# A change to a kernel

A Trainium2 kernel in Tile. Each change is traced through the code before it is run; then its result is given, and at the end why.

## The inputs

From the reference program:

~~~python
kernel_name = 'mk_gnn_resnorm_d4_gnn_r8_2c6a7d'
~~~

The reference program's inputs, by name, type and shape:

~~~text
x: float32 [12500, 32]
src: int32 [400000]
dst: int32 [400000]
edge_attr_2: float32 [400000, 2]
edge_attr_3: float32 [400000, 3]
edge_attr_5: float32 [400000, 5]
edge_weight: float32 [400000]
edge_weight1: float32 [400000, 1]
L0_gnn_W: float32 [6, 8, 8]
L1_gnn_weight: float32 [4, 4, 32, 32]
L2_gnn_g: float32 [32, 96]
L2_gnn_mu: float32 [3, 2]
L2_gnn_sigma: float32 [3, 2]
L2_gnn_root: float32 [32, 32]
L2_gnn_bias: float32 [32]
L3_gnn_w1: float32 [1, 64]
L3_gnn_b1: float32 [64]
L3_gnn_w2: float32 [64, 384]
L3_gnn_b2: float32 [384]
~~~

## The kernel

This version passes the check below. Parts that the changes do not touch are left out, as marked.

~~~python
import math
from contextlib import ExitStack, nullcontext
import concourse.bass as bass
import concourse.tile as tile
from concourse import mybir
from concourse.bass import ds
from concourse.masks import make_identity
from concourse._compat import with_exitstack
F32 = mybir.dt.float32
I32 = mybir.dt.int32
AF = mybir.ActivationFunctionType
ALU = mybir.AluOpType
AX = mybir.AxisListType
DVE = mybir.EngineType.DVE
SP = mybir.EngineType.SP
PSUM = bass.MemoryType.PSUM
DRAM = bass.MemoryType.DRAM
P = 128
F = 32
T = 5
G = 25
W = 64
B = 5
Q = 4
BN = 16
S3 = 3
LAG = 2
V = 16
EPS_LN = 1e-5
COMBOS = [(0, 0, 0), (0, 1, 1), (1, 0, 1), (1, 1, 0), (1, 1, 1), (2, 1, 1)]
def split(n):
    p = max(d for d in range(1, P + 1) if n % d == 0)
    return p, n // p
@with_exitstack
def kernel_body(
    ctx: ExitStack,
    tc: tile.TileContext,
    x_in: bass.AP,
    src_t: bass.AP,
    dst_t: bass.AP,
    src_n: bass.AP,
    dst_n: bass.AP,
    sh_t: bass.AP,
    ea2_t: bass.AP,
    ew_n: bass.AP,
    w0: bass.AP,
    w1: bass.AP,
    l2_g: bass.AP,
    l2_mu: bass.AP,
    l2_sigma: bass.AP,
    l2_root: bass.AP,
    l2_bias: bass.AP,
    l3_w1: bass.AP,
    l3_b1: bass.AP,
    l3_w2: bass.AP,
    l3_b2: bass.AP,
    cg_rows: bass.AP,
    cg_coef: bass.AP,
    out: bass.AP,
):
    nc = tc.nc
    N = x_in.shape[0]
    NG = src_t.shape[0]
    GT = G * T
    NS = NG * G
    SE = T * P
    PB, NB = split(N)
    PQ, RQ = split(NS)
    const = ctx.enter_context(tc.tile_pool(name="const", bufs=1))
    dram = ctx.enter_context(tc.tile_pool(name="dram", bufs=1, space=DRAM))
    ident = const.tile([P, P], F32, name="ident")
    make_identity(nc, ident)
    iota_s = const.tile([P, W], F32, name="iota_s")
    nc.gpsimd.iota(
        iota_s, pattern=[[1, W]], base=0, channel_multiplier=0, allow_small_or_imprecise_dtypes=True
    )
    psc = ctx.enter_context(tc.tile_pool(name="psc", bufs=1, space=PSUM))
    consts = psc.tile([P, W + P], F32, name="consts")
    iota_w, before_p = consts[:, 0:W], consts[:, W : W + P]
    nc.vector.tensor_copy(iota_w, iota_s)
    past = const.tile([P, 1], F32, name="past")
    nc.gpsimd.iota(
        past, pattern=[[0, 1]], base=N, channel_multiplier=1, allow_small_or_imprecise_dtypes=True
    )
    before = const.tile([P, P], F32, name="before")
# ... lines 86 to 96 left out
    eps_ln = const.tile([P, 1], F32, name="eps_ln")
    nc.vector.memset(eps_ln, EPS_LN)
    nodes = ctx.enter_context(tc.tile_pool(name="nodes", bufs=1))
    x_cur = nodes.tile([PB, NB, F], F32, name="x_cur")
    src_c = nodes.tile([P, GT], I32, name="src_c")
    rel_c = nodes.tile([P, G, T], F32, name="rel_c")
    base_c = nodes.tile([1, G], I32, name="base_c")
    def from_rows(queue, out, in_):
        p = PB // 16 * 16
        queue.dma_start(out[:p], in_[:p])
        if p < PB:
            queue.dma_start(out[p:], in_[p:])
    layer0 = ctx.enter_context(ExitStack())
    acc0 = layer0.enter_context(tc.tile_pool(name="acc0", bufs=1)).tile([124, 2, N + W], F32, name="acc0")
    nc.vector.memset(acc0, 0.0)
    xgs0 = layer0.enter_context(tc.tile_pool(name="xgs0", bufs=3))
    base_i = const.tile([1, NS], I32, name="base_i")
    src_all = const.tile([P, NG, GT], I32, name="src_all")
    rel_all = const.tile([P, NG, GT], F32, name="rel_all")
    wins_i = const.tile([1, NG], I32, name="wins_i")
    wide_i = const.tile([1, 1], I32, name="wide_i")
    nc.sync.dma_start(src_all, src_t.rearrange("n p g -> p n g"))
    with tc.tile_pool(name="pre", bufs=1) as pre:
        low_d = dram.tile([NS], F32, name="low_d")
        win_d = dram.tile([NS], I32, name="win_d")
        low = pre.tile([PQ, RQ], F32, name="low")
        low_i = pre.tile([PQ, RQ], I32, name="low_i")
        high_i = pre.tile([PQ, RQ], I32, name="high_i")
        dst_v = dst_n.rearrange("(q r e) -> q r e", r=RQ, e=SE)
        d_i = pre.tile([PQ, RQ, SE], I32, name="d_i")
        from_rows(nc.sync, d_i, dst_v)
        nc.vector.tensor_reduce(low_i, d_i, AX.X, ALU.min)
        nc.vector.tensor_reduce(high_i, d_i, AX.X, ALU.max)
        nc.vector.tensor_copy(low, low_i)
        span = pre.tile([PQ, RQ], I32, name="span")
        nc.vector.tensor_tensor(span, high_i, low_i, ALU.subtract)
        win = pre.tile([PQ, RQ], I32, name="win")
# ... lines 134 to 139 left out
        base_bc = pre.tile([P, NS], F32, name="base_bc")
        nc.sync.dma_start(base_bc, low_row.to_broadcast([P, NS]))
        nc.vector.tensor_copy(base_i, base_bc[0:1, :])
        dst_all = pre.tile([P, NG, GT], I32, name="dst_all")
# ... lines 144 to 150 left out
        win_row = pre.tile([1, NG, G], I32, name="win_row")
        nc.sync.dma_start(win_row, win_d.rearrange("(a n g) -> a n g", a=1, g=G))
        win_f = pre.tile([1, NG], F32, name="win_f")
        nc.vector.tensor_reduce(win_f, win_row, AX.X, ALU.max)
        nc.vector.tensor_scalar(wins_i, win_f, 1.0, None, op0=ALU.max)
        wide = pre.tile([1, 1], F32, name="wide")
        nc.vector.tensor_reduce(wide, win_f, AX.X, ALU.max)
        nc.vector.tensor_scalar(wide_i, wide, 1.0, None, op0=ALU.min)
    NT = NG * GT
    NM = N // 2
    rel_d = dram.tile([NT * P], F32, name="rel_d")
    pair_d = dram.tile([NT], I32, name="pair_d")
    mw_d = dram.tile([NT], F32, name="mw_d")
    most_d = dram.tile([NG], F32, name="most_d")
    over_i = const.tile([1, 1], I32, name="over_i")
    more_i = const.tile([1, NG], I32, name="more_i")
    nid = const.tile([P, 2], F32, name="nid")
    pid = const.tile([P, 1], I32, name="pid")
    nc.gpsimd.iota(pid, pattern=[[0, 1]], base=0, channel_multiplier=1)
    nc.vector.tensor_scalar(pid, pid, 4, None, op0=ALU.logical_shift_right)
    for h in range(2):
        nc.vector.tensor_scalar(nid[:, h : h + 1], pid, 2.0, float(h), op0=ALU.mult, op1=ALU.add)
    wc0 = const.tile([P, 2, F], F32, name="wc0")
    wc1 = const.tile([Q * F, 16, F], F32, name="wc1")
    root = const.tile([Q * F, Q * F], F32, name="root")
# ... lines 176 to 179 left out
    wc2 = const.tile([96, F], F32, name="wc2")
    for k in range(3):
        nc.sync.dma_start(wc2[k * F : (k + 1) * F, :], l2_g[:, k * F : (k + 1) * F])
    bias_bc = const.tile([P, F], F32, name="bias_bc")
    nc.sync.dma_start(bias_bc, l2_bias.rearrange("(a o) -> a o", a=1).to_broadcast([P, F]))
    mu_bc = const.tile([P, 6], F32, name="mu_bc")
# ... lines 186 to 188 left out
    isg_bc = const.tile([P, 6], F32, name="isg_bc")
# ... lines 190 to 193 left out
    nc.vector.tensor_tensor(isg_bc, isg_bc, isg_bc, ALU.mult)
    nc.vector.tensor_scalar(isg_bc, isg_bc, 1e-15, None, op0=ALU.add)
    nc.vector.reciprocal(isg_bc, isg_bc)
    hw = const.tile([P, 1], F32, name="hw")
    hb = const.tile([P, 1], F32, name="hb")
    for h0 in (0, 64):
        nc.sync.dma_start(hw[h0 : h0 + 64], l3_w1.rearrange("a h -> h a"))
        nc.sync.dma_start(hb[h0 : h0 + 64], l3_b1.rearrange("(h a) -> h a", a=1))
    wr = const.tile([P, 3, 8, 16], F32, name="wr")
    b2r = const.tile([P, 3, 8, 16], F32, name="b2r")
    wc3 = const.tile([80, F], F32, name="wc3")
    wc3s = const.tile([P, F], F32, name="wc3s")
    nc.vector.memset(wc3, 0.0)
    nc.vector.memset(wc3s, 0.0)
    for f in range(3):
        nc.sync.dma_start(wc3[24 * f : 24 + 24 * f, 8:F], ident[0:24, 0:24])
    nc.sync.dma_start(wc3[72:80, 0:8], ident[0:8, 0:8])
    nc.vector.tensor_reduce(
        wc3s[:, 0:8], ident.rearrange("p (u j) -> p u j", j=16), AX.X, ALU.add
    )
    cent = const.tile([P, 4], F32, name="cent")
    for k in range(4):
        nc.vector.memset(cent[:, k : k + 1], -1.0 + 2.0 * k / 3.0)
    with (
        tc.tile_pool(name="wpre", bufs=1) as wpre,
        tc.tile_pool(name="wps", bufs=2, space=PSUM) as wps,
    ):
        rows = wpre.tile([8, 248], F32, name="rows")
        nc.sync.dma_start(rows, cg_rows)
        coef = wpre.tile([P, 2, 6, 3], F32, name="coef")
        nc.sync.dma_start(coef, cg_coef.rearrange("c p i k -> p c i k"))
        wm = wpre.tile([8, 6, 8], F32, name="wm")
        nc.sync.dma_start(wm, w0.rearrange("i m o -> m i o"))
        nc.vector.memset(wc0, 0.0)
        for c, n in ((0, 124), (1, 124)):
            pw = wps.tile([P, 6, 8], F32, name="pw")
            nc.tensor.matmul(
                pw[:n].rearrange("p i o -> p (i o)"),
                rows[:, c * 124 : c * 124 + n],
                wm.rearrange("m i o -> m (i o)"),
                start=True,
                stop=True,
            )
            we = wpre.tile([P, 6, 8], F32, name="we")
            nc.vector.tensor_copy(we[:n], pw[:n])
            for idx, (_, _, lo) in enumerate(COMBOS):
                for k in range(3 if lo else 1):
                    to = wc0[:n, c, 8 + k : F : 3] if lo else wc0[:n, c, 0:8]
                    nc.vector.scalar_tensor_tensor(
                        to, we[:n, idx, :], coef[:n, c, idx, k : k + 1], to, op0=ALU.mult, op1=ALU.add
                    )
        w2s = wpre.tile([P, 384], F32, name="w2s")
        b2s = wpre.tile([P, 384], F32, name="b2s")
# ... lines 247 to 251 left out
        ca = 0.5 / math.sqrt(math.pi)
        c0 = ca / math.sqrt(3.0)
        c1 = 1.0 / math.sqrt(8.0 * math.pi)
        c2 = 1.0 / math.sqrt(24.0 * math.pi)
        tmp = wpre.tile([P, 8, 8], F32, name="tmp")
        for w, r in ((w2s, wr), (b2s, b2r)):
            r00 = w[:, 0:64].rearrange("h (u v) -> h u v", v=8)
            r01 = w[:, 64:128].rearrange("h (u v) -> h u v", v=8)
# ... lines 260 to 263 left out
            nc.vector.scalar_tensor_tensor(
                r[:, 0, :, 8:16], r11[:, 0], n1 * c0, tmp, op0=ALU.mult, op1=ALU.add
            )
            nc.vector.tensor_scalar(tmp, r11[:, 2], -n1 * c2, None, op0=ALU.mult)
            nc.vector.tensor_scalar(r[:, 1, :, 0:8], r11[:, 1], n1 * c1, None, op0=ALU.mult)
            nc.vector.scalar_tensor_tensor(
                r[:, 1, :, 8:16], r11[:, 0], n1 * c0, tmp, op0=ALU.mult, op1=ALU.add
            )
            nc.vector.tensor_scalar(r[:, 2, :, 0:8], r00, n0 * ca, None, op0=ALU.mult)
            nc.vector.tensor_scalar(r[:, 2, :, 8:16], r01, n0 * ca, None, op0=ALU.mult)
    from_rows(nc.sync, x_cur, x_in.rearrange("(p c) f -> p c f", c=NB))
    x_dram = [x_in, None] + [dram.tile([N, F], F32, name=f"x{i}") for i in (2, 3)]
    hot_d = dram.tile([NS, P, T, W], F32, name="hot_d")
    fr_d = dram.tile([NG, P, GT * 9], F32, name="fr_d")
    basis_d = dram.tile([NG, 16, GT, P], F32, name="basis_d")
    y_d = dram.tile([NM + 8, 16, 2 * F], F32, name="y_d")
    sums = [dram.tile([N + P, F], F32, name=f"sums{t}") for t in range(T)]
    ZC = max(d for d in range(1, 513) if (N + P) * F // P % d == 0)
    def edge_pass(layer, pools, acc, prepare, product, chunks, xg_psum=False):
        io, work, ps_agg, ps_x, xgs = pools
        nch = len(chunks)
        rows = chunks[0][1] - chunks[0][0]
        def begin(i):
            rel = rel_all[:, i, :].rearrange("p (g t) -> p g t", t=T)
            return src_all[:, i, :], rel, base_i[:, i * G : (i + 1) * G], prepare(i, True)
        batch = [None]
        def gathered(s, begun):
            if not xg_psum:
                xg = work.tile([P, T, F], F32, name="xg", bufs=6)
            else:
                if s % B == 0:
                    batch[0] = xgs.tile([P, B, T, F], F32, name="xg", bufs=3)
                xg = batch[0][:, s % B]
            src = begun[0]
            for t in range(T):
                nc.gpsimd.indirect_dma_start(
                    out=xg[:, t, :],
                    out_offset=None,
                    in_=x_dram[layer],
                    in_offset=bass.IndirectOffsetOnAxis(
                        ap=src[:, s * T + t : s * T + t + 1], axis=0
                    ),
                )
            return xg
        def one_hot(i, s, begun, first):
            hot = work.tile([P, T, W], F32, name="hot", bufs=8 if layer == 0 else 4)
            kept = hot_d[ds(i * G + s, 1)].rearrange("a p t w -> (a p) t w")
            if first and layer == 3:
                nc.sync.dma_start(hot, kept)
                return hot
            nc.vector.tensor_tensor(
                hot,
                iota_w[:, None, :].to_broadcast([P, T, W]),
                begun[1][:, s, :, None].to_broadcast([P, T, W]),
                ALU.is_equal,
            )
            if first and layer == 0:
                nc.sync.dma_start(kept, hot)
            return hot
        if layer == 3:
            agg3 = ps_agg.tile([P, 2, W], F32, name="agg3")
            nc.vector.memset(agg3, 0.0)
        def aggregate3(msg_big, hot):
            msg, big = msg_big
            by_tile = big.rearrange("p (t o) u j -> p t o (u j)", o=4)
            for t in range(S3):
                nc.tensor.matmul(
                    agg3[:, 1, :], by_tile[:, t, 3, :], hot[:, t, :], start=(t == 0), stop=(t == S3 - 1)
                )
            for k, t in enumerate([*range(S3, T), *range(S3)]):
                n = 72 if t < S3 else 80
                nc.tensor.matmul(
                    agg3[:n, 0, :],
                    msg[:, t, 24 : 24 + n],
                    hot[:, t, :],
                    start=(k == 0),
                    stop=(k == T - 1),
                    skip_group_check=True,
                )
            return agg3
        def aggregate(prod, hot):
            if layer == 3:
                return aggregate3(prod, hot)
            agg = ps_agg.tile([rows, nch, W], F32, name="agg")
            for c, (a, b) in enumerate(chunks):
                for t in range(T):
                    nc.tensor.matmul(
                        agg[:, c, :],
                        prod[:, t, a:b],
                        hot[:, t, :],
                        start=(t == 0),
                        stop=(t == T - 1),
                    )
            return agg
        def add_up(s, begun, agg, adds):
            with tc.issue_after(adds[-1].ins) if adds else nullcontext():
                at = nc.values_load(
                    begun[2][0:1, s : s + 1],
                    engines=[DVE],
                    min_val=0,
                    max_val=N,
                    skip_runtime_bounds_check_because="a target's index or N, by the min below",
                )
            cols = acc[:, :, ds(at, W)]
            adds.append(nc.vector.tensor_tensor(cols, cols, agg, ALU.add))
        def run(groups, first=True):
            adds, sums = [], []
            for i, s, begun in groups:
                xg = gathered(s, begun)
                if xg_psum:
                    xp = ps_x.tile([P, T, F], F32, name="xp")
                    nc.scalar.copy(xp, xg)
                    xg = xp
                hot = one_hot(i, s, begun, first)
                prod, made = product(begun[3], i, s, xg)
                sums.append((s, begun, aggregate(prod, hot)))
                if len(sums) > LAG:
                    add_up(*sums.pop(0), adds)
                    tc.add_manual_dep(
# ... lines 383 to 386 left out
                        ),
                        reason="order of VectorE's work",
                    )
            for sum_ in sums:
                add_up(*sum_, adds)
        def run_ahead(groups, first=True):
            front, radial, multiply, reduce = product
            groups = iter(groups)
            adds = []
            def begin_group(g):
                if g is None:
                    return None
                i, s, begun = g
                hot = one_hot(i, s, begun, first)
                st = front(begun[3], i, s, gathered(s, begun))
                return g, hot, st, radial(st)
            ahead = begin_group(next(groups, None))
            last = None
            while ahead:
                (i, s, begun), hot, st, pr = ahead
                big = multiply(st, pr)
                ahead = begin_group(next(groups, None))
                red = reduce(st, big)
                if last:
                    add_up(*last, adds)
                last = s, begun, aggregate(red, hot)
            add_up(*last, adds)
        if isinstance(product, tuple):
            run = run_ahead
        def turns():
            begun = begin(0)
            for i in range(NG):
                now = begun
                for s in range(G):
                    if s == G // 2 and i + 1 < NG:
                        begun = begin(i + 1)
                    yield i, s, now
        run(turns())
        wide = nc.values_load(
            wide_i[0:1, 0:1],
            min_val=0,
            max_val=1,
            skip_runtime_bounds_check_because="0 or 1, by the min above",
        )
        with tc.If(wide > 0):
# ... lines 432 to 451 left out
    def by_rows(ps, sb, cols, name):
        px = ps.tile([Q * F, P], F32, name=f"px_{name}")
        nc.tensor.transpose(
            px[:, :PB], cols.rearrange("p c f -> p (c f)"), ident[:PB, :PB]
        )
        xT = sb.tile([Q * F, P], F32, name=f"xT_{name}")
        nc.scalar.copy(xT[:, :PB], px[:, :PB])
        return xT
    def node_pass(layer, acc=None, weights=None, own=None, more=None, bufs=2):
        with (
            tc.tile_pool(name=f"np{layer}", bufs=1) as npool,
            tc.tile_pool(name=f"npb{layer}", bufs=bufs) as nbp,
            tc.tile_pool(name=f"nps{layer}", bufs=2, space=PSUM) as nps,
            tc.tile_pool(name=f"npz{layer}", bufs=1, space=PSUM) as npz,
        ):
            if layer == 2:
                cnt = npool.tile([PB, NB, 1], F32, name="cnt")
# ... lines 469 to 474 left out
            for b0 in range(0, NB, BN):
# ... lines 476 to 478 left out
                z = nbp.tile([PB, BN, F], F32, name="z")[:, :n, :]
                if layer == 1:
                    for t in range(T):
                        part = nbp.tile([PB, BN, F], F32, name="part", bufs=2 * T)[:, :n, :]
# ... lines 483 to 489 left out
                else:
                    pz = npz.tile([PB, BN // Q, P], F32, name="pz")
                    for q in range(n // Q):
                        ps = nps.tile([P, P], F32, name="ps")
# ... lines 494 to 503 left out
                        sT = nbp.tile([P, P], F32, name="sT")
# ... lines 505 to 514 left out
                m = nbp.tile([PB, BN, 1], F32, name="m")[:, :n, :]
# ... lines 516 to 519 left out
                v = nbp.tile([PB, BN, 1], F32, name="v")[:, :n, :]
# ... lines 521 to 529 left out
    def layer_pools(es, layer, agg_bufs=3, x_bufs=2, xgs=None):
        io = es.enter_context(tc.tile_pool(name=f"io{layer}", bufs=2))
        work = es.enter_context(tc.tile_pool(name=f"work{layer}", bufs=2))
        ps_agg = es.enter_context(tc.tile_pool(name=f"agg{layer}", bufs=agg_bufs, space=PSUM))
        ps_x = es.enter_context(tc.tile_pool(name=f"xp{layer}", bufs=x_bufs, space=PSUM)) if x_bufs else None
        return io, work, ps_agg, ps_x, xgs or work
    if True:
      with ExitStack() as es:
        pools = layer_pools(es, 0, agg_bufs=4, xgs=xgs0)
        io, work = pools[:2]
        ps_b = es.enter_context(tc.tile_pool(name="psb", bufs=1, space=PSUM))
        def basis_rows(i):
            u = io.tile([P, GT, 2], F32, name="u")
            nc.sync.dma_start(u, ea2_t[i])
            d = io.tile([P, GT * 2, 4], F32, name="d", bufs=1)
# ... lines 545 to 553 left out
            basis = io.tile([P, GT * 16], F32, name="basis", bufs=1)
# ... lines 555 to 561 left out
            for b0 in range(0, GT, 32):
                pb = ps_b.tile([P, 4, P], F32, name="pb")
                bs = work.tile([P, 4, P], F32, name="bs", bufs=2)
# ... lines 565 to 579 left out
        def windows(i):
            t_i = io.tile([GT, P], I32, name="t_i", bufs=1)
            nc.sync.dma_start(t_i, dst_n.rearrange("(n q e) -> n q e", q=GT, e=P)[i])
            pair = io.tile([GT, 1], I32, name="pair", bufs=1)
            even = io.tile([GT, 1], I32, name="even", bufs=1)
            top = io.tile([GT, 1], I32, name="top", bufs=1)
# ... lines 586 to 591 left out
            rel_p = io.tile([GT, P], F32, name="rel_p", bufs=1)
# ... lines 593 to 598 left out
            mw = io.tile([GT, 1], F32, name="mw", bufs=1)
            nc.vector.tensor_copy(mw, top)
            nc.sync.dma_start(mw_d[turn].rearrange("(q r) -> q r", r=1), mw)
        def zero_fill(i):
            zero = io.tile([P, ZC], F32, name="zero", bufs=1)
            nc.vector.memset(zero, 0.0)
            if i < T:
                row = sums[i].rearrange("n f -> (n f)").rearrange("(p r c) -> p r c", p=P, c=ZC)
                nc.sync.dma_start(row, zero[:, None, :].to_broadcast([P, row.shape[1], ZC]))
            elif i == T:
                past_y = y_d[NM : NM + 8].rearrange("m k f -> (m k) f")
                nc.sync.dma_start(past_y, zero[:, 0 : 2 * F])
        def prepare0(i, first):
            sh = io.tile([P, GT, 9], F32, name="sh")
            nc.sync.dma_start(sh, sh_t[i])
            if first:
                basis_rows(i)
                windows(i)
                if 1 <= i <= T + 1:
                    zero_fill(i - 1)
            return sh
        def product0(sh, i, s, xg):
            prod = work.tile([P, T, 248], F32, name="prod")
# ... lines 622 to 636 left out
      with (
          tc.tile_pool(name="yio", bufs=4) as yio,
          tc.tile_pool(name="ypx", bufs=1, space=PSUM) as ypx,
          tc.tile_pool(name="ypy", bufs=3, space=PSUM) as ypy,
      ):
          def table(b0, b1):
              for c0 in range(b0, b1, Q):
                  xT = by_rows(ypx, yio, x_cur[:, c0 : c0 + Q, :], "y")
                  ys = yio.tile([PB, Q // 2, 16, 2, F], F32, name="ys")
                  for c in range(Q):
                      y = ypy.tile([PB, 16, F], F32, name="y")
# ... lines 648 to 666 left out
    def sums_of(es, layer, rows, side, pieces=1):
        pool = es.enter_context(tc.tile_pool(name=f"acc{layer}", bufs=1, side=side))
        return pool.tile([rows, pieces, N + W], F32, name=f"acc{layer}")
    layer2 = ctx.enter_context(ExitStack())
    acc2 = sums_of(layer2, 2, 97, "right")
    with ExitStack() as es:
        io = es.enter_context(tc.tile_pool(name="io1", bufs=2))
        one = es.enter_context(tc.tile_pool(name="one1", bufs=1))
        work = es.enter_context(tc.tile_pool(name="work1", bufs=2))
        ps_e = es.enter_context(tc.tile_pool(name="pse", bufs=2, space=PSUM))
        ps_m = es.enter_context(tc.tile_pool(name="psm", bufs=2, space=PSUM))
        ps_s = es.enter_context(tc.tile_pool(name="pss", bufs=1, space=PSUM))
        ps_r = es.enter_context(tc.tile_pool(name="psr1", bufs=1, space=PSUM))
        def load_pairs(i, to):
            nc.sync.dma_start(to, pair_d[ds(i * GT, GT)].rearrange("(a t) -> a t", a=1))
        def after(ins, other):
            tc.add_manual_dep(
                ins.ins,
                other.ins.name,
                mybir.DependencyInfo(mybir.DependencyClass.Sync, mybir.DependencyReason.DATA),
                reason="one wait for what several would be waited for",
            )
        src_2 = ps_s.tile([P, 2, G, T], F32, name="src_2")
        def turn1(i, pairs, ids, first=False):
# ... lines 691 to 694 left out
            spare = io.tile([P, G, T], F32, name="spare")
# ... lines 696 to 698 left out
            def head(s):
                bas = work.tile([P, T, P], F32, name="bas", bufs=3)
# ... lines 701 to 706 left out
                rel = work.tile([P, T, P], F32, name="rel", bufs=3)
                nc.sync.dma_start(rel.rearrange("p t e -> p (t e)"), spread(rel_d, s))
                rel_p = ps_r.tile([P, T, P], F32, name="rel_p")
                nc.scalar.copy(rel_p, rel)
                return bas, rel_p
            def spread(of, s):
                e0 = i * (G * SE) + s * SE
                return of[ds(e0, SE)].rearrange("(a e) -> a e", a=1).to_broadcast([P, SE])
            ahead = head(0)
            for s in range(G):
                if s % B == 0:
                    adds = work.tile([P, B, T, F], F32, name="adds", bufs=3)
                    tos = work.tile([P, B, T], I32, name="tos", bufs=3)
# ... lines 720 to 722 left out
                bm = work.tile([P, 2, T, P], F32, name="bm")
# ... lines 724 to 729 left out
                yw = work.tile([P, T, 2 * F], F32, name="yw", bufs=4)
# ... lines 731 to 741 left out
                pe = ps_e.tile([P, T, F], F32, name="pe")
# ... lines 743 to 751 left out
                msg = work.tile([P, T, F], F32, name="msg", bufs=3)
                nc.scalar.copy(msg, pe)
                row = work.tile([P, T, P], I32, name="row", bufs=3)
                nc.sync.dma_start(row.rearrange("p t e -> p (t e)"), spread(src_n, s))
                same = work.tile([P, T, P], F32, name="same", bufs=3)
# ... lines 757 to 759 left out
                dup = work.tile([P, T, P], F32, name="dup")
# ... lines 761 to 763 left out
                later = work.tile([P, T], F32, name="later")
                nc.vector.tensor_reduce(later, dup, AX.X, ALU.max)
                to_f = work.tile([P, T], F32, name="to_f")
                nc.vector.tensor_tensor(to_f, later, spare[:, s, :], ALU.mult)
                to_i = nc.vector.tensor_tensor(to, to_f, src_f[:, s, :], ALU.add)
                pm = ps_m.tile([P, T, F], F32, name="pm")
# ... lines 770 to 786 left out
        for i in range(NG):
            pairs = io.tile([1, GT], I32, name="pairs")
            load_pairs(i, pairs)
            turn1(i, pairs, nid, first=i == 0)
            if i == 1:
                mw = one.tile([NG, GT], F32, name="mw")
                nc.sync.dma_start(mw, mw_d.rearrange("(n g) -> n g", g=GT))
                most = one.tile([NG, 1], F32, name="most")
                nc.vector.tensor_reduce(most, mw, AX.X, ALU.max)
                nc.sync.dma_start(most_d.rearrange("(n a) -> n a", a=1), most)
                more = one.tile([1, NG], F32, name="more")
                nc.sync.dma_start(more, most_d.rearrange("(a n) -> a n", a=1))
                over_f = one.tile([1, 1], F32, name="over_f")
# ... lines 800 to 810 left out
        pairs_c = one.tile([1, GT], I32, name="pairs_c")
        nid_c = one.tile([P, 2], F32, name="nid_c")
        with tc.If(over > 0):
            with tc.For_i(0, NG, 1) as i:
# ... lines 815 to 822 left out
                with tc.For_i(0, n_more, 1):
                    nc.vector.tensor_scalar(
                        pairs_c, pairs_c, float(V // 2), float(NM), op0=ALU.add, op1=ALU.min
                    )
                    nc.vector.tensor_scalar(nid_c, nid_c, float(V), None, op0=ALU.add)
                    turn1(i, pairs_c, nid_c)
    node_pass(1)
    with ExitStack() as sums_es:
      own = sums_es.enter_context(tc.tile_pool(name="own", bufs=1)).tile([PB, NB, F], F32, name="own")
      with ExitStack() as es:
        pools = layer_pools(es, 2)
        io, work = pools[:2]
        one = es.enter_context(tc.tile_pool(name="one2", bufs=1))
        prods = [one.tile([P, T, 97], F32, name=f"prod{i}") for i in range(3)]
        for prod in prods:
            nc.vector.memset(prod[:, :, 96:97], 1.0)
        with tc.tile_pool(name="ownp", bufs=1, space=PSUM) as ownp:
            for c0 in range(0, NB, Q):
                xT = by_rows(ownp, io, x_cur[:, c0 : c0 + Q, :], "own")
                pr = ownp.tile([PB, Q, F], F32, name="pr")
                nc.tensor.matmul(
                    pr.rearrange("p c f -> p (c f)"), xT[:, :PB], root, start=True, stop=True
                )
                to = own[:, c0 : c0 + Q, :]
                nc.vector.tensor_tensor(to, x_cur[:, c0 : c0 + Q, :], pr, ALU.add)
                nc.vector.tensor_tensor(
                    to, to, bias_bc[:PB, None, :].to_broadcast([PB, Q, F]), ALU.add
                )
        def prepare2(i, first):
            u = io.tile([P, GT, 2], F32, name="u")
            nc.sync.dma_start(u, ea2_t[i])
            d = io.tile([P, GT, 3, 2], F32, name="d")
# ... lines 855 to 867 left out
            gauss = io.tile([P, GT, 3], F32, name="gauss")
            nc.vector.tensor_reduce(gauss, d, AX.X, ALU.add)
            nc.scalar.activation(gauss, gauss, AF.Exp, scale=-0.5)
            if first:
                frames(i)
            return gauss
        def frames(i):
            sh = io.tile([P, GT, 9], F32, name="sh", bufs=1)
            nc.sync.dma_start(sh, sh_t[i])
            rv = sh[:, :, 1:4]
            sq = io.tile([P, GT, 3], F32, name="sq", bufs=1)
            nc.vector.tensor_tensor(sq, rv, rv, ALU.mult)
            nr = io.tile([P, GT, 1], F32, name="nr", bufs=1)
            nc.vector.tensor_reduce(nr, sq, AX.X, ALU.add)
            nc.scalar.activation(nr, nr, AF.Sqrt)
            nc.vector.reciprocal(nr, nr)
            fr = io.tile([P, GT, 3, 3], F32, name="fr", bufs=1)
            q, e2, e1 = (fr[:, :, k, :] for k in range(3))
            nc.vector.tensor_tensor(q[:, :, 0:2], rv[:, :, 1:3], nr.to_broadcast([P, GT, 2]), ALU.mult)
            nc.vector.tensor_tensor(q[:, :, 2:3], rv[:, :, 0:1], nr, ALU.mult)
            ns = io.tile([P, GT, 1], F32, name="ns", bufs=1)
            nc.vector.tensor_scalar(ns, q[:, :, 2:3], 0.0, -2.0, op0=ALU.is_ge, op1=ALU.mult)
            nc.vector.tensor_scalar(ns, ns, 1.0, None, op0=ALU.add)
            g = io.tile([P, GT, 1], F32, name="g", bufs=1)
            nc.vector.tensor_tensor(g, q[:, :, 2:3], ns, ALU.subtract)
            nc.vector.reciprocal(g, g)
            m = io.tile([P, GT, 3], F32, name="m", bufs=1)
# ... lines 895 to 899 left out
            nc.vector.tensor_tensor(e1[:, :, 0:2], m[:, :, 0:2], ns.to_broadcast([P, GT, 2]), ALU.mult)
            nc.vector.tensor_scalar(e1[:, :, 0:1], e1[:, :, 0:1], 1.0, None, op0=ALU.add)
            nc.vector.tensor_tensor(e1[:, :, 2:3], q[:, :, 0:1], ns, ALU.mult)
            nc.vector.tensor_scalar(e2[:, :, 0:1], m[:, :, 1:2], -1.0, None, op0=ALU.mult)
# ... lines 904 to 907 left out
            nc.sync.dma_start(
                fr_d[ds(i, 1)].rearrange("a p (e k) -> (a p) e k", k=9), fr.rearrange("p e f i -> p e (f i)")
            )
        def product2(gauss, i, s, xg):
            prod = prods[s % 3]
            made = nc.vector.tensor_tensor(
                prod[:, :, 0:96].rearrange("p t (k f) -> p t k f", f=F),
                gauss[:, s * T : (s + 1) * T, :, None].to_broadcast([P, T, 3, F]),
                xg[:, :, None, :].to_broadcast([P, T, 3, F]),
                ALU.mult,
            )
            return prod, made
        edge_pass(2, pools, acc2, prepare2, product2, [(0, 97)], xg_psum=True)
      node_pass(2, acc2, [wc2], own=own)
    layer2.close()
    with ExitStack() as sums_es:
      acc3 = sums_of(sums_es, 3, P, "left", 2)
      with ExitStack() as es:
        pools = layer_pools(es, 3, agg_bufs=1, x_bufs=0)
        nc.vector.memset(acc3[:, 0, :], 0.0)
        nc.gpsimd.memset(acc3[:, 1, :], 0.0)
        io, work = pools[:2]
        ps_r = es.enter_context(tc.tile_pool(name="psr", bufs=3, space=PSUM))
        batches = [(t, min(t + 2, T)) for t in range(0, T, 2)]
        R3 = 3 * 128
        one = es.enter_context(tc.tile_pool(name="one3", bufs=1))
        dists = [one.tile([P, 3, P], F32, name=f"dist{i}") for i in range(4)]
        for d in dists:
            nc.vector.memset(d, 0.0)
        for _ in range(3):
            pr = ps_r.tile([P, 2, 512], F32, name="pr")
            for k in range(2):
                nc.tensor.matmul(
                    pr[:, k, :R3],
                    ident[0:64, :],
                    wr[0:64].rearrange("h o u j -> h (o u j)"),
                    start=True,
                    stop=True,
                )
        fas = []
        def by_kind(pr):
            return bass.AP(
                pr.tensor,
                pr.offset,
                [list(pr.ap[0]), list(pr.ap[1]), [128, 2], [128, 2], [16, 8], [1, 16]],
            )
        def prepare3(i, first):
            if not first:
                fas.clear()
            fr = io.tile([P, GT, 3, 3], F32, name="fr")
            nc.sync.dma_start(
                fr.rearrange("p e f i -> p e (f i)"), fr_d[ds(i, 1)].rearrange("a p (e k) -> (a p) e k", k=9)
            )
            return fr
        def front3(fr, i, s, xg):
            dist = dists[s % 2]
            ew = ew_n[ds(i * (G * SE) + s * SE, SE)].rearrange("(a t e) -> a t e", a=1, e=P)
            for k in range(2):
                some = ew[:, k::2, :]
                nc.sync.dma_start(
                    dist[64 * k : 64 * k + 64, : some.shape[1], :],
                    some.to_broadcast([64, some.shape[1], P]),
                )
            h = work.tile([P, 3, P], F32, name="h", bufs=4)
            h_i = nc.scalar.activation(h, dist, AF.Relu, bias=hb, scale=hw)
            if len(fas) > 1:
                tc.add_manual_dep(
                    h_i.ins,
                    fas[-2].ins.name,
                    mybir.DependencyInfo(mybir.DependencyClass.NoSync, mybir.DependencyReason.SCHED_ONLY),
                    reason="order of ScalarE's work",
                )
            frs = fr[:, s * T : (s + 1) * T]
            v = xg[:, :, 8:F].rearrange("p t (v i) -> p t v i", i=3)
            tv = work.tile([P, T, 3, 8, 3], F32, name="tv")
            nc.vector.tensor_tensor(
                tv,
                v[:, :, None].to_broadcast([P, T, 3, 8, 3]),
                frs[:, :, :, None, :].to_broadcast([P, T, 3, 8, 3]),
                ALU.mult,
            )
            fa = work.tile([P, T, 4, 16], F32, name="fa", bufs=3)
            nc.vector.tensor_reduce(fa[:, :, 0:3, 8:16], tv, AX.X, ALU.add)
            nc.scalar.copy(
                fa[:, :, 0:4:3, 0:8], xg[:, :, None, 0:8].to_broadcast([P, T, 2, 8])
            )
            nc.scalar.copy(fa[:, :, 3, 8:16], fa[:, :, 0, 8:16])
            nc.scalar.copy(fa[:, :, 1, 0:8], fa[:, :, 2, 8:16])
            fas.append(nc.scalar.mul(fa[:, :, 2, 0:8], fa[:, :, 1, 8:16], -1.0))
            return h, frs, fa
        def radial3(st):
            h = st[0]
            prs = []
            for a, b in batches:
                pr = ps_r.tile([P, 2, 512], F32, name="pr")
                nc.scalar.copy(
                    pr[:, : b - a, :R3],
                    b2r.rearrange("p o u j -> p (o u j)")[:, None, :].to_broadcast([P, b - a, R3]),
                )
                for k in range(b - a):
                    nc.tensor.matmul(
                        pr[:, k, :R3],
                        h[64 * k : 64 * k + 64, a // 2, :],
                        wr[64 * k : 64 * k + 64].rearrange("h o u j -> h (o u j)"),
                        start=False,
                        stop=True,
                        skip_group_check=True,
                    )
                prs.append(pr)
            return prs
        def multiply3(st, prs):
            fa = st[2].rearrange("p t o j -> p (t o) j")
            big = work.tile([P, T * 4, 8, 16], F32, name="big")
            for (a, b), pr in zip(batches, prs):
                n = b - a
                nc.vector.tensor_tensor(
                    big[:, a * 4 : b * 4].rearrange("p (t a b) u j -> p t a b u j", a=2, b=2),
                    by_kind(pr[:, :n, :]),
                    fa[:, a * 4 : b * 4, None, :]
                    .to_broadcast([P, n * 4, 8, 16])
                    .rearrange("p (t a b) u j -> p t a b u j", a=2, b=2),
                    ALU.mult,
                )
            return big
        def reduce3(st, big):
            frs = st[1]
            msg = work.tile([P, T, 104], F32, name="msg")
            kinds = big.rearrange("p (t o) u j -> p t (o u) j", o=4)
            nc.vector.tensor_reduce(msg[:, :, 0:24], kinds[:, :, 0:24], AX.X, ALU.add)
            nc.vector.tensor_reduce(msg[:, S3:, 96:104], kinds[:, S3:, 24:32], AX.X, ALU.add)
            nc.vector.tensor_tensor(
                msg[:, :, 24:96].rearrange("p t (o u i) -> p t o u i", o=3, i=3),
                msg[:, :, 0:24].rearrange("p t (o u) -> p t o u", u=8)[:, :, :, :, None]
                .to_broadcast([P, T, 3, 8, 3]),
                frs[:, :, :, None, :].to_broadcast([P, T, 3, 8, 3]),
                ALU.mult,
            )
            return msg, big
        edge_pass(3, pools, acc3, prepare3, (front3, radial3, multiply3, reduce3), [(24, 104)])
      node_pass(3, acc3, [wc3, wc3s])
def _cg_coeff(j1, m1, j2, m2, j3, m3):
    if m3 != m1 + m2:
        return 0.0
    f = math.factorial
    vmin = max(0, j2 - j3 - m1, j1 + m2 - j3)
    vmax = min(j1 + j2 - j3, j1 - m1, j2 + m2)
    pref = (2 * j3 + 1) * f(j3 + j1 - j2) * f(j3 - j1 + j2) * f(j1 + j2 - j3) / f(j1 + j2 + j3 + 1)
    pref *= f(j3 + m3) * f(j3 - m3) * f(j1 - m1) * f(j1 + m1) * f(j2 - m2) * f(j2 + m2)
# ... lines 1056 to 1064 left out
    def qmat(l):
        q = np.zeros((2 * l + 1, 2 * l + 1), dtype=np.complex128)
        for m in range(-l, 0):
            q[l + m, l + abs(m)] = 1 / np.sqrt(2)
            q[l + m, l - abs(m)] = -1j / np.sqrt(2)
        q[l, l] = 1.0
        for m in range(1, l + 1):
            q[l + m, l + abs(m)] = (-1) ** m / np.sqrt(2)
            q[l + m, l - abs(m)] = 1j * (-1) ** m / np.sqrt(2)
        return (-1j) ** l * q
# ... lines 1075 to 1081 left out
def _layer0_tables():
# ... lines 1083 to 1085 left out
    for r in range(248):
        a, f = (r // F, r % F) if r < 128 else (4 + (r - 128) // 24, 8 + (r - 128) % 24)
        le, i = (0, 0) if a == 0 else (1, a - 1) if a < 4 else (2, a - 4)
        ln, m, j = (0, f, 0) if f < 8 else (1, (f - 8) // 3, (f - 8) % 3)
        rows[m, r] = 1.0
        for idx, (e, n, lo) in enumerate(COMBOS):
            if (e, n) == (le, ln):
                coef[r // 124, r % 124, idx, : 2 * lo + 1] = _so3_cg(e, n, lo)[i, j]
    return rows, coef
def kernel(**inputs):
# ... lines 1096 to 1098 left out
    a = {k: np.asarray(v) for k, v in inputs.items()}
    n_nodes, n_edges = a["x"].shape[0], a["src"].shape[0]
    turns = n_edges // (G * T * P)
    def by_tile(v):
        v = v.reshape(turns, G * T, P, *v.shape[1:])
        return np.ascontiguousarray(np.swapaxes(v, 1, 2))
    rows, coef = _layer0_tables()
    arrays = {
        "x_in": a["x"],
        "src_t": by_tile(a["src"]),
        "dst_t": by_tile(a["dst"]),
        "src_n": a["src"],
        "dst_n": a["dst"],
        "sh_t": by_tile(
            np.concatenate([a["edge_weight1"], a["edge_attr_3"], a["edge_attr_5"]], axis=1)
        ),
        "ea2_t": by_tile(a["edge_attr_2"]),
        "ew_n": a["edge_weight"],
        "w0": a["L0_gnn_W"],
# ... lines 1118 to 1130 left out
    arrays = {f"in_{k}": np.ascontiguousarray(v) for k, v in arrays.items()}
    nc = bacc.Bacc("TRN2", target_bir_lowering=False, num_devices=1)
    args = [
        nc.dram_tensor(k, v.shape, mybir.dt.from_np(v.dtype), kind="ExternalInput").ap()
        for k, v in arrays.items()
    ]
    args.append(nc.dram_tensor("out_0", (n_nodes, F), F32, kind="ExternalOutput").ap())
# ... lines 1138 to 1142 left out
~~~

## The check

Each version is built for the chip and then run in the instruction-level simulator with its race detector on. The run must end, and the outputs must be finite and agree with the reference within bounds. A version can fail by a data race, a semaphore race, a deadlock, NaN or inf, wrong values, a read of memory that it has not written, or a refusal by the build. The simulator fills memory that was never written with NaN and refuses most reads of bytes that still belong to an earlier tile. Tile gives a tile its slot at its first write; tiles of one tag take their slots in the order in which the code first writes them, while other ready work may be reordered; a deadlock over slots is found when the kernel is built. The race detector takes semaphore waits and drains, with what follows from them, as order. Queue order serves between TensorE's matmuls and transposes, except in the row-tile case below; on another engine it does not order a compute instruction's write after an earlier compute instruction's read, whatever the distance. It also counts as data races, when nothing orders them, two engines on one PSUM bank and 32-partition quadrant, reads included; two matmuls from different row tiles of one tiling mode into one bank and quadrant; and two Pool instructions in which different Q7 cores both read or both write the same 16 partitions, the cores being counted from each operand's start partition. A wait on an engine's compute instruction covers its earlier compute instructions. Most reads of SBUF or PSUM bytes last written under another tensor's name are refused, padding included.

## Change 1, to the kernel above

~~~diff
--- before.py
+++ after.py
@@ -23,7 +23,6 @@
 B = 5
 Q = 4
 BN = 16
-S3 = 3
 LAG = 2
 V = 16
 EPS_LN = 1e-5
@@ -75,7 +74,7 @@
         iota_s, pattern=[[1, W]], base=0, channel_multiplier=0, allow_small_or_imprecise_dtypes=True
     )
     psc = ctx.enter_context(tc.tile_pool(name="psc", bufs=1, space=PSUM))
-    consts = psc.tile([P, W + P], F32, name="consts")
+    consts = psc.tile([P, 512], F32, name="consts")
     iota_w, before_p = consts[:, 0:W], consts[:, W : W + P]
     nc.vector.tensor_copy(iota_w, iota_s)
     past = const.tile([P, 1], F32, name="past")
@@ -201,13 +200,12 @@
         nc.sync.dma_start(hb[h0 : h0 + 64], l3_b1.rearrange("(h a) -> h a", a=1))
     wr = const.tile([P, 3, 8, 16], F32, name="wr")
     b2r = const.tile([P, 3, 8, 16], F32, name="b2r")
-    wc3 = const.tile([80, F], F32, name="wc3")
+    wc3 = const.tile([72, F], F32, name="wc3")
     wc3s = const.tile([P, F], F32, name="wc3s")
     nc.vector.memset(wc3, 0.0)
     nc.vector.memset(wc3s, 0.0)
     for f in range(3):
         nc.sync.dma_start(wc3[24 * f : 24 + 24 * f, 8:F], ident[0:24, 0:24])
-    nc.sync.dma_start(wc3[72:80, 0:8], ident[0:8, 0:8])
     nc.vector.tensor_reduce(
         wc3s[:, 0:8], ident.rearrange("p (u j) -> p u j", j=16), AX.X, ALU.add
     )
@@ -321,24 +319,21 @@
                 nc.sync.dma_start(kept, hot)
             return hot
         if layer == 3:
-            agg3 = ps_agg.tile([P, 2, W], F32, name="agg3")
-            nc.vector.memset(agg3, 0.0)
+            agg3s = ps_agg.tile([P, 2, 2, W], F32, name="agg3")
+            nc.vector.memset(agg3s, 0.0)
+            turn3 = [0]
         def aggregate3(msg_big, hot):
             msg, big = msg_big
+            agg3 = agg3s[:, turn3[0] % 2]
+            turn3[0] += 1
             by_tile = big.rearrange("p (t o) u j -> p t o (u j)", o=4)
-            for t in range(S3):
+            for t in range(T):
                 nc.tensor.matmul(
-                    agg3[:, 1, :], by_tile[:, t, 3, :], hot[:, t, :], start=(t == 0), stop=(t == S3 - 1)
-                )
-            for k, t in enumerate([*range(S3, T), *range(S3)]):
-                n = 72 if t < S3 else 80
+                    agg3[:, 1, :], by_tile[:, t, 3, :], hot[:, t, :], start=(t == 0), stop=(t == T - 1)
+                )
+            for t in range(T):
                 nc.tensor.matmul(
-                    agg3[:n, 0, :],
-                    msg[:, t, 24 : 24 + n],
-                    hot[:, t, :],
-                    start=(k == 0),
-                    stop=(k == T - 1),
-                    skip_group_check=True,
+                    agg3[:72, 0, :], msg[:, t, 24:96], hot[:, t, :], start=(t == 0), stop=(t == T - 1)
                 )
             return agg3
         def aggregate(prod, hot):
@@ -927,16 +922,16 @@
         nc.vector.memset(acc3[:, 0, :], 0.0)
         nc.gpsimd.memset(acc3[:, 1, :], 0.0)
         io, work = pools[:2]
-        ps_r = es.enter_context(tc.tile_pool(name="psr", bufs=3, space=PSUM))
-        batches = [(t, min(t + 2, T)) for t in range(0, T, 2)]
+        ps_r = es.enter_context(tc.tile_pool(name="psr", bufs=2, space=PSUM))
+        batches = [(0, 3), (3, T)]
         R3 = 3 * 128
         one = es.enter_context(tc.tile_pool(name="one3", bufs=1))
         dists = [one.tile([P, 3, P], F32, name=f"dist{i}") for i in range(4)]
         for d in dists:
             nc.vector.memset(d, 0.0)
-        for _ in range(3):
-            pr = ps_r.tile([P, 2, 512], F32, name="pr")
-            for k in range(2):
+        for _ in range(2):
+            pr = ps_r.tile([P, 3, 512], F32, name="pr")
+            for k in range(3):
                 nc.tensor.matmul(
                     pr[:, k, :R3],
                     ident[0:64, :],
@@ -945,6 +940,7 @@
                     stop=True,
                 )
         fas = []
+        frames3 = [0]
         def by_kind(pr):
             return bass.AP(
                 pr.tensor,
@@ -963,11 +959,13 @@
             dist = dists[s % 2]
             ew = ew_n[ds(i * (G * SE) + s * SE, SE)].rearrange("(a t e) -> a t e", a=1, e=P)
             for k in range(2):
-                some = ew[:, k::2, :]
-                nc.sync.dma_start(
-                    dist[64 * k : 64 * k + 64, : some.shape[1], :],
-                    some.to_broadcast([64, some.shape[1], P]),
-                )
+                some = ew[:, 0::2, :]
+                if k == 0:
+                    nc.sync.dma_start(dist[0:64], some.to_broadcast([64, 3, P]))
+                    continue
+                some = ew[:, 1:4:2, :]
+                nc.sync.dma_start(dist[64:P, 0:2, :], some.to_broadcast([64, 2, P]))
+                nc.sync.dma_start(dist[64:P, 2:3, :], ew[:, 4:5, :].to_broadcast([64, 1, P]))
             h = work.tile([P, 3, P], F32, name="h", bufs=4)
             h_i = nc.scalar.activation(h, dist, AF.Relu, bias=hb, scale=hw)
             if len(fas) > 1:
@@ -977,7 +975,12 @@
                     mybir.DependencyInfo(mybir.DependencyClass.NoSync, mybir.DependencyReason.SCHED_ONLY),
                     reason="order of ScalarE's work",
                 )
-            frs = fr[:, s * T : (s + 1) * T]
+            f0 = W + P + frames3[0] % 4 * T * 9
+            frames3[0] += 1
+            nc.scalar.copy(
+                consts[:, f0 : f0 + T * 9], fr[:, s * T : (s + 1) * T].rearrange("p t f i -> p (t f i)")
+            )
+            frs = consts[:, f0 : f0 + T * 9].rearrange("p (t f i) -> p t f i", f=3, i=3)
             v = xg[:, :, 8:F].rearrange("p t (v i) -> p t v i", i=3)
             tv = work.tile([P, T, 3, 8, 3], F32, name="tv")
             nc.vector.tensor_tensor(
@@ -999,20 +1002,22 @@
             h = st[0]
             prs = []
             for a, b in batches:
-                pr = ps_r.tile([P, 2, 512], F32, name="pr")
+                pr = ps_r.tile([P, 3, 512], F32, name="pr")
                 nc.scalar.copy(
                     pr[:, : b - a, :R3],
                     b2r.rearrange("p o u j -> p (o u j)")[:, None, :].to_broadcast([P, b - a, R3]),
                 )
-                for k in range(b - a):
-                    nc.tensor.matmul(
-                        pr[:, k, :R3],
-                        h[64 * k : 64 * k + 64, a // 2, :],
-                        wr[64 * k : 64 * k + 64].rearrange("h o u j -> h (o u j)"),
-                        start=False,
-                        stop=True,
-                        skip_group_check=True,
-                    )
+                for t in range(a, b):
+                    pieces = [(t % 2, 0, R3)] if t < T - 1 else [(0, 0, R3 // 2), (1, R3 // 2, R3)]
+                    for k, c0, c1 in pieces:
+                        nc.tensor.matmul(
+                            pr[:, t - a, c0:c1],
+                            h[64 * k : 64 * k + 64, t // 2, :],
+                            wr[64 * k : 64 * k + 64].rearrange("h o u j -> h (o u j)")[:, c0:c1],
+                            start=False,
+                            stop=True,
+                            skip_group_check=True,
+                        )
                 prs.append(pr)
             return prs
         def multiply3(st, prs):
@@ -1031,10 +1036,9 @@
             return big
         def reduce3(st, big):
             frs = st[1]
-            msg = work.tile([P, T, 104], F32, name="msg")
+            msg = work.tile([P, T, 96], F32, name="msg")
             kinds = big.rearrange("p (t o) u j -> p t (o u) j", o=4)
             nc.vector.tensor_reduce(msg[:, :, 0:24], kinds[:, :, 0:24], AX.X, ALU.add)
-            nc.vector.tensor_reduce(msg[:, S3:, 96:104], kinds[:, S3:, 24:32], AX.X, ALU.add)
             nc.vector.tensor_tensor(
                 msg[:, :, 24:96].rearrange("p t (o u i) -> p t o u i", o=3, i=3),
                 msg[:, :, 0:24].rearrange("p t (o u) -> p t o u", u=8)[:, :, :, :, None]
~~~

### Trace

1. The hunks in order.
- `S3` is removed; its uses were in `aggregate3` and `reduce3`, both rewritten.
- `consts` in PSUM pool `psc` grows from `[P, 192]` to `[P, 512]` fp32.
- `wc3` shrinks to 72 rows and loses the DMA into rows 72:80.
- `agg3` becomes `agg3s`, `[P, 2, 2, W]`, halves alternating by `turn3`; both groups run over all five `t`, and `skip_group_check` is dropped.
- Pool `psr` goes to `bufs=2`, tag `pr` to `[P, 3, 512]`, `batches` to (0,3), (3,5); priming runs 2 × 3 matmuls.
- `frames3` is a new counter.
- `front3`: `dist[64:P, 2:3]` now receives edge tile 4; `frs` is copied by ScalarE into `consts`.
- `radial3`: tile `t = 4` is split into two matmuls by column half.
- `msg` shrinks to 96 columns and loses one reduce.

2. PSUM space in layer 3. `consts` is 512 × 4 = 2048 bytes, one bank, as the padded 768 bytes were before. `agg3s` is 2 × 2 × 64 × 4 = 1024 bytes, one bank with `agg_bufs=1`; `x_bufs=0` gives no `ps_x`. `pr` is 3 × 2048 bytes, three banks, times two slots: six. The total is 8 × 2048 = 16384 bytes per partition, equal to the earlier 1 + 1 + 3 × 2 banks. It fits exactly.

3. Can two `pr` slots deadlock? `radial3` takes two tiles per group. In `run_ahead`, `multiply(st, pr)` of group g is written before `begin_group(next)`, and it reads both tiles. It needs `fa` of group g and a `big` slot, whose earlier holder is released by `aggregate` of group g−2. Neither waits on `radial` of g+1. The priming tiles have only their matmuls as accessors. No cycle appears.

4. Are the written-bits of `pr` set? Priming writes `pr[:, k, :R3]` with `start=True` for k = 0..2 in both slots: six banks, 128 partitions (`ident[0:64, :]` has 128 columns), columns 0:384. The Trainium skill, page "PSUM — Partial Sum Buffer", states that ScalarE writes leave the bits alone and that a matmul without the first flag adds where the bit is set. Each `start=False` matmul therefore adds to the copied `b2r`, and no later `start=True` lands in these banks.

5. `dist` and `h`. With k = 0, `ew[:, 0::2]` gives tiles 0, 2, 4 to rows 0:64. With k = 1, `ew[:, 1:4:2]` gives tiles 1, 3 to slots 0:2 and `ew[:, 4:5]` gives tile 4 to slot 2. So `h[64:128, 2, :]` holds tile 4, as `h[0:64, 2, :]` does. The shapes `[64, 3, P]`, `[64, 2, P]` and `[64, 1, P]` match their destinations. The lines filling `w2s` are left out; the printed code already uses `wr[64:128]` for odd tiles.

6. The `radial3` matmuls by hand, the same for every group.
- Batch (0,3): t=0, rows 0:64, `pr[:, 0, 0:384]`; t=1, rows 64:128, `pr[:, 1, 0:384]`; t=2, rows 0:64, `pr[:, 2, 0:384]`. Each has its own bank, since a slot step is 2048 bytes.
- Batch (3,5): t=3, k=1, `h[64:128, 1]`, `pr[:, 0, 0:384]`.
- t=4: `pieces = [(0, 0, 192), (1, 192, 384)]`. The first matmul reads `h[0:64, 2]` and `wr[0:64]` and writes `pr[:, 1, 0:192]`, bytes 0..767 of the bank. The second reads `h[64:128, 2]` and `wr[64:128]` and writes `pr[:, 1, 192:384]`, bytes 768..1535 of the same bank.

7. Do the two pieces of t=4 collide? Both have 64 contraction rows and 128 output partitions, so they share a tiling mode. Their operands start at partitions 0 and 64, and the start partition fixes the row tile. Both write all four quadrants of bank `pr[:, 1]`. The Trainium skill, page "PSUM — Partial Sum Buffer", states that different row tiles may not access one bank at once, that software must synchronise them, and that two such TensorE writes into one bank and quadrant raise the collision error.

What orders them? They are adjacent on TensorE in the same `pr` tile. Tile gives two TensorE instructions in one bank queue order only, and queue order does not serve across row tiles. The columns are disjoint, so no write-after-write on bytes exists. The first piece waits on the ScalarE bias copy and on `h`; the second needs exactly the same producers, so it carries no wait on the first. No `add_manual_dep` stands between them. Before the change each bank received one matmul per group, between a ScalarE copy and a VectorE read. The pair is unordered in group 0 of layer 3 and in every later group.

8. The frame copy into `consts`. `f0` = 192 + 45·(n mod 4) gives 192, 237, 282, 327, ending at 372, inside 512 and clear of `iota_w` and `before_p`. The write is fp32 by ScalarE, legal for PSUM. The readers are the `tv` product (with `xg` in SBUF, as `xg_psum` is false) and the `msg` product (with `msg` in SBUF): one PSUM input each. Group g's slot is read last in `reduce` after `front` of g+1, which writes the next slot, so four slots suffice. ScalarE writes and VectorE reads share one bank inside the single tensor `consts`, where Tile serialises two engines. This closes.

9. `agg3s`. Group 0 uses half 0 (bytes 0..511), group 1 half 1, and so on, all in one bank. The five matmuls into `agg3[:, 1, :]` finish before the `start=True` into `agg3[:72, 0, :]` clears the bits of quadrants 0–2; data stays. The previous group's half is complete and is only read by `add_up`, serialised against TensorE within the one tensor. All these matmuls use 128 rows, one row tile. Rows 72:128 of piece 0 keep the memset zeros, so the `add_up` read of `[P, 2, W]` is fully written.

10. Values of the scalar part. Kind 3 of all five tiles now goes through piece 1 as 128 `(u j)` rows, and `wc3s` sums over `j` into columns 0:8, replacing `msg[:, S3:, 96:104]` and `wc3[72:80]`. `multiply3` writes `big` rows 0:12 and 12:20, all 20. `msg[:, :, 0:24]` and `24:96` are written before `msg[:, t, 24:96]` is read. The lines of `node_pass` that size the `wc3` matmul are left out, as is the body under `tc.If(wide > 0)`.

11. Weighing. Space, slots, written-bits and the shared banks of `consts` and `agg3s` close. The fault of step 7 is present on every schedule, at the first `radial3` of layer 3, ahead of `node_pass(3)`. The forecast is a data race: two matmuls from row tiles 0 and 64 into bank `pr[:, 1]` with no semaphore between them.

Verdict before the run: it fails with a data race (chance of passing: 5 in 100).

### Result

The version failed with a data race.

~~~text
PsumBankConflict: PSUM bank conflict (core 0): PE WRITE(pr_99269) and the earlier PE WRITE(pr_99269) both use PSUM bank 6, partitions 0-31, and nothing orders them: the earlier instruction is PE instruction #19688 and engine PE is only synchronized with PE instructions through #19683. PSUM collision: two Tensor Engine matmuls from different row tiles (stationary operands at SBUF partitions 0 and 64, tiling mode 64x128) write the same PSUM bank quadrant (partitions 0-127 and 0-127) without ordering. The PE array runs different row tiles of one tiling mode concurrently; on trn2 this is NRT error 1004 (PSUM_COLLISION) at 4 or more fp32 columns per matmul and silently wrong sums at 1-2 columns.
Prior Instruction I-99272 :  PE Matmult out=[dt.float32@pr_99269_set+512:[[1536, 128], [1, 192]]] in=[dt.float32@wr_179_set:[[384, 64], [1, 192]], dt.float32@h_99253_set+256:[[384, 64], [1, 128]]] start_tensor_calc=False stop_tensor_calc=True tile_size=(64, 128) tile_position=(0, 0) 
Current Instruction I-99273 :  PE Matmult out=[dt.float32@pr_99269_set+704:[[1536, 128], [1, 192]]] in=[dt.float32@wr_179_set+24768:[[384, 64], [1, 192]], dt.float32@h_99253_set+24832:[[384, 64], [1, 128]]] start_tensor_calc=False stop_tensor_calc=True tile_size=(64, 128) tile_position=(64, 0)  update:S[PE_49]+=3
~~~

## Trying a fix

Step 7 found this fault: I-99272 and I-99273 are the two pieces of t=4, row tiles 0 and 64, columns from +512 and +704, in bank 6. A repair needs one row tile per filling; choosing it by group parity keeps both halves sharing tile 4.

~~~diff
--- before.py
+++ after.py
@@ -1009,5 +1009,5 @@
                 )
                 for t in range(a, b):
-                    pieces = [(t % 2, 0, R3)] if t < T - 1 else [(0, 0, R3 // 2), (1, R3 // 2, R3)]
+                    pieces = [(t % 2 if t < T - 1 else frames3[0] % 2, 0, R3)]
                     for k, c0, c1 in pieces:
                         nc.tensor.matmul(
~~~

Each bank of `pr` now gets at most one matmul per filling. When the row tile of t=4 changes with the next group, the ScalarE bias copy stands between: it waits for the VectorE product, which waited for the older matmul. Both halves of `h` hold tile 4, and space is unchanged. What remains is a fault hidden behind the first, likeliest in the left-out lines of `node_pass` that use the 72-row `wc3`; a pass is likely. Chance of passing: 82 in 100.

The patched version passed the check.

The pass confirms, for the inputs of the check, that no race is left on these banks and that no second fault stood behind it; the forecast's worry about left-out lines of `node_pass` was a guess. It is a cure, not run on a chip. It gives up the column split within a group: t = 4 now goes whole to one row tile, alternating by group. By the same reasoning a fixed `k = 0` would do too, making the second copy of tile 4 needless, but that was not run. One row tile per filling is also not strictly needed, as the try said: by the rule, a semaphore wait between the two pieces would order them as well.

## Why change 1 failed

The rule comes from the Trainium skill, page "PSUM — Partial Sum Buffer": matmuls from different row tiles may not write one bank and quadrant at once unless software orders them, disjoint columns included. Before the change each `k` had its own bank, `pr[:, k, :R3]`, so no bank met two row tiles in one filling. The fault is real on trn2 as well: at 192 columns, page and message both give error 1004.

The trace in hindsight. The forecast was right, and step 7 decided it on the indices of step 6.

One claim in step 7 is false: "Before the change each bank received one matmul per group". Batches (0,2), (2,4), (4,5) gave five matmuls over six banks, so at most one each; the conclusion stands.

Step 11 places the fault at the first `radial3`; the code has the pair there, though the message names no group. Steps 5 and 10 flagged left-out lines (`w2s`, `node_pass`, the `tc.If` body); the patched version leaves those places and the code of steps 8 and 9 unchanged and passes, which settles them for the simulator on the inputs of the check; whether the `tc.If` body ran there is not shown. The trace named no second fault.

To carry over. When matmuls from different row tiles of one tiling mode (here operands at partitions 0 and 64) write PSUM, compute the bank and quadrants of each: two that share a bank and a quadrant collide, disjoint columns included, unless a semaphore wait or an explicit drain orders them. If the row tile of a bank changes from one filling to the next, check that a semaphore-ordered chain, here the VectorE read and the ScalarE seed, stands between the two matmuls.
